# A change to a kernel

A Trainium2 kernel in raw Bass. Each change is traced through the code before it is run; then its result is given, and at the end why.

## The inputs

The reference program's inputs, by name, type and shape:

~~~text
L0_attn_x: float32 [2, 1024, 128]
L0_attn_qkv_w: float32 [384, 128]
L0_attn_qkv_b: float32 [384]
L0_attn_out_w: float32 [128, 128]
L0_attn_out_b: float32 [128]
L0_ffn_ln1_weight: float32 [128]
L0_ffn_ln1_bias: float32 [128]
L0_ffn_ln2_weight: float32 [128]
L0_ffn_ln2_bias: float32 [128]
L0_ffn_qkv_weight: float32 [256, 128]
L0_ffn_proj_weight: float32 [128, 128]
L0_ffn_router_weight: float32 [128, 8]
L0_ffn_moe_w1: float32 [8, 128, 512]
L0_ffn_moe_w2: float32 [8, 512, 128]
~~~

## The kernel

This version passes the check below. Parts that the changes do not touch are left out, as marked.

~~~python
from contextlib import ExitStack
import concourse.bass as bass
from concourse import mybir
F32 = mybir.dt.float32
BF16 = mybir.dt.bfloat16
U32 = mybir.dt.uint32
ALU = mybir.AluOpType
ACT = mybir.ActivationFunctionType
AX = mybir.AxisListType
P = 128
S = 2
N = 1024
D = 128
H = 16
DH = D // H
NB = N // P
NT = S * NB
HALF = N // 2
QUARTER = N // 4
RING = 3
WIDE_RING = 7
TURN_COLS = 32
GROUP = 4
KEPT = 2 * GROUP
SCALE = float(DH) ** -0.5
PARTS = 3
PRODUCTS = PARTS * PARTS * DH
ROW_ALIBI = PRODUCTS
ROW_MAX = ROW_ALIBI + 3 * NB
K_MAX = ROW_MAX
K_EXP = ROW_MAX + PARTS
SLOTS = 4
SAVED = (48, 16, 16, 48)
FIRST = 3
PIECE_BANK = (6, 0, 1, 5, 1, 2, 7, 0)
V_BANK = (2, 7, 6, 0)
TURN_BANK = (4, 5, 3, 4)
W_BANK, LATE_BANK, LAST_BANK = 3, 1, 2
TC = 4
UNITS_C = H // 2
UNITS = NT // TC * UNITS_C
PAIRS_C = UNITS_C // 2
PAIRS = UNITS // 2
HALVES = 2 * UNITS
SPANS = ((0, 4), (4, 4), (8, 4), (12, 2), (14, 2))
BANDS = len(SPANS)
LAST = BANDS - 1
PER_S = 2
FOURS = 24
SMALL = 3
EXPERTS = 8
TOP = 2
CAP = 640
CT = CAP // P
F = 512
FT = F // P
KV = 8
QKV = 256
EPS = 1e-5
LAST_BANKS = (6, 7, 2, 3, 4)
XW = D + 2
TO = D
WEIGHT = D + 1
SMALL_DMAS = 9
WEIGHT_DMAS = 4
FILLS = EXPERTS + TOP * NT // 8
SCATTERS = 2
LAST_GROUPS = ((0, 2), (2, 4), (4, 8), (8, 12), (12, 14), (14, 16))
(RECIP_A, RECIP_B, TURN, PROJECT, HID, STATS0, ROOT0, X1, L1, T1, QKV_MM, SCORE, EXP2, MIX, ATT_T, PROJECT2, HID2,
 STATS2, ROOT2, X2, T2, LOGITS, LESS_MAX, EXP_LOGITS, ROUTE_A, ROUTE_B, RANK, SLOT, SCATTER0, SCATTER1, SCATTER2,
 SCATTER3) = range(32)
STAGES = SCATTER3 + 1
ENTRIES = (PROJECT, T1, QKV_MM, ATT_T, PROJECT2, T2, LOGITS, RANK)
FIRST_AT = {RECIP_A: 3, RECIP_B: 4, TURN: 5, PROJECT: 6, HID: 6, STATS0: 6, ROOT0: 7, X1: 7, L1: 9, T1: 10, QKV_MM: 11,
            SCORE: 11, EXP2: 11, MIX: 11, ATT_T: 11, PROJECT2: 12, HID2: 12, STATS2: 12, ROOT2: 13, X2: 13, T2: 15,
            LOGITS: 16, LESS_MAX: 16, EXP_LOGITS: 17, ROUTE_A: 17, ROUTE_B: 18, RANK: 19, SLOT: 19, SCATTER0: 20,
            SCATTER1: 21, SCATTER2: 22, SCATTER3: 23}
AT = (
    FIRST_AT,
    FIRST_AT,
    {RECIP_A: 3, RECIP_B: 4, TURN: 5, PROJECT: 6, HID: 6, STATS0: 6, ROOT0: 7, X1: 7, L1: 9, T1: 10, QKV_MM: 11,
     SCORE: 11.5, EXP2: 12.25, MIX: 12.5, ATT_T: 13.5, PROJECT2: 14, HID2: 14, STATS2: 14.25, ROOT2: 14.25, X2: 14.5,
     T2: 15.5},
    {RECIP_A: 3, TURN: 3, PROJECT: 4.5, HID: 4.75, STATS0: 4.75, ROOT0: 4.75, X1: 5.25, L1: 6, T1: 6.75, QKV_MM: 7,
     SCORE: 7.25, EXP2: 7.5, MIX: 7.75},
)
TAIL_FIRST = ((LOGITS, 2), (ATT_T, 3))
TAIL = TAIL_FIRST + ((LESS_MAX, 2), (EXP_LOGITS, 2), (PROJECT2, 3), (ROUTE_A, 2), (HID2, 3), (STATS2, 3), (ROOT2, 3),
                     (ROUTE_B, 2), (X2, 3), (RANK, 2), (T2, 3), (RECIP_A, 4), (TURN, 4), (SLOT, 2), (PROJECT, 4),
                     (LOGITS, 3), (HID, 4), (STATS0, 4), (ROOT0, 4), (LESS_MAX, 3), (EXP_LOGITS, 3), (X1, 4),
                     (SCATTER0, 2), (SCATTER1, 2), (ROUTE_A, 3), (L1, 4), (T1, 4), (QKV_MM, 4), (ROUTE_B, 3),
                     (SCATTER2, 2), (SCORE, 4), (RANK, 3), (SCATTER3, 2), (EXP2, 4), (MIX, 4), (ATT_T, 4), (PROJECT2, 4),
                     (SLOT, 3), (HID2, 4), (STATS2, 4), (SCATTER0, 3), (ROOT2, 4), (X2, 4), (T2, 4), (SCATTER1, 3),
                     (LOGITS, 4), (LESS_MAX, 4), (EXP_LOGITS, 4), (ROUTE_A, 4), (ROUTE_B, 4), (RANK, 4), (SLOT, 4),
                     (SCATTER0, 4), (SCATTER1, 4))
def units_of(c):
    return UNITS_C * SPANS[c][1] // TC
def first_unit(c):
    return sum(units_of(k) for k in range(c))
def entries(stage, c):
    return SPANS[c][1] // 2 if stage == QKV_MM else 1
def hooks(half, places=range(4)):
    for place in places:
        for c in range(LAST):
            at = half + place / 4 - 2 * first_unit(c + 1)
            for stage in range(STAGES):
                if AT[c].get(stage, HALVES) == at:
                    yield stage, c
def ring_places():
    exps, late, n, wide = {}, {}, 0, 0
    for half in range(HALVES):
        if half == HALVES - 4:
            wide = n
        for place in range(4):
            for stage, c in hooks(half, (place,)):
                if stage in ENTRIES:
                    late[stage, c] = n
                    n += entries(stage, c)
            if place < 2:
                first = GROUP * (half % 2) + 2 * place
                for j in range(first, first + 2):
                    for e in range(2):
                        exps[half // 2, j, e] = n
                        n += 1
    for stage, c in TAIL:
        if stage in ENTRIES:
            late[stage, c] = n
            n += entries(stage, c)
    return exps, late, wide
EXP_PLACE, LATE_PLACE, WIDE = ring_places()
def ring_of(n):
    return n % RING if n < WIDE else (n - WIDE + RING) % WIDE_RING
def heads_in(m):
    return 4 if m >= FOURS else 2
def head_of(m, e):
    n = heads_in(m)
    u = m % (H // n)
    return 2 * n * (u // 2) + 2 * e + u % 2
def first_block(m):
    return NB // 2 + NB // 4 * ((m - FOURS) // SLOTS) if m >= FOURS else NB // 2 * (m // UNITS_C % 2)
def blocks_in(m):
    return NB // heads_in(m)
TABLES = 2
def loads_of(m):
    if m < FOURS:
        return 5 - 4 * (m == 0) + (m % UNITS_C < SLOTS)
    return (10, 10, 9, 9, 5, 5, 5, 5)[m - FOURS]
def loads_by(m):
    return sum(loads_of(k) for k in range(m % SLOTS, m + 1, SLOTS))
def body(nc, t):
    with ExitStack() as ctx:
        def sb(name, shape, dt=F32):
            return ctx.enter_context(nc.sbuf_tensor(name, shape, dt))
        def sem(name):
            return ctx.enter_context(nc.semaphore(name))
        ps = ctx.enter_context(nc.psum_tensor("ps", [P, 8, 512], F32))
# ... lines 157 to 162 left out
        before, ones = sb("before", [P, P], BF16), sb("ones", [P, P], BF16)
        expert_rank, expert_base = sb("expert_rank", [P, TC * EXPERTS]), sb("expert_base", [P, TC * EXPERTS])
        to_row = sb("to_row", [P, TOP, NT])
        zeros, blank = sb("zeros", [P, 8 * D]), sb("blank", [P, CT, XW])
# ... lines 167 to 172 left out
        k_late = sb("k_late", [P, H // 2, N], BF16)
        parts = k_late[:, 0:6, :].rearrange("p a n -> p (a n)").rearrange("p (y i n) -> p y i n", y=4, i=PARTS)
        v_all = sb("v_all", [P, S * H, NB, DH])
        q_stacks = sb("q_stacks", [K_EXP, SLOTS, N], BF16)
        k_stacks = sb("k_stacks", [K_EXP, SLOTS, 2, N], BF16)
        slope_eye = sb("slope_eye", [P, H, P], BF16)
        v_unit = sb("v_unit", [P, SLOTS, NB, 4, 32])
        distance = sb("distance", [P, P], BF16)
        row_max, max_rest = sb("row_max", [P, 2, NB]), sb("max_rest", [P, 2, NB])
        max_parts, max_turned = sb("max_parts", [P, 2, TURN_COLS], BF16), sb("max_turned", [P, 2, TURN_COLS], BF16)
        no_bits = sb("no_bits", [P, NB])
        probs = sb("probs", [P, KEPT, N])
        out_t = sb("out_t", [P, 2, QUARTER])
        qkv = sb("qkv", [P, NT, QKV])
        x_t = qkv[:, 0:8, :].rearrange("p a n -> p (a n)")
        proj = qkv[:, 8:12, :].rearrange("p (b a) n -> p b (a n)", b=2)
        rest = qkv[:, 12:16, :].rearrange("p (b a) n -> p b (a n)", b=2)
        got = qkv
        heads = sb("heads", [P, 2, 2, 2, QUARTER])
        proj_rest = heads[:].rearrange("p b q k n -> p (b q) (k n)")
        turned = sb("turned", [P, 2, TC * P])
        moved = sb("moved", [P, 2, TC * P])
        hid = sb("hid", [P, 2, TC, D])
        l1 = sb("l1", [P, 2, TC, D])
        prod_mix = sb("prod_mix", [P, 2, TC, 2, D])
        prod, mix = prod_mix[:, 0], prod_mix[:, 1]
        row_of = [sb(f"row_of{k}", [P, NT, XW]) for k in range(TOP)]
        stats = sb("stats", [P, TC, 6])
        mv = [sb(f"mv{i}", [P, NT, 2]) for i in range(3)]
        last_stats = sb("last_stats", [P, NT, 6])
        var_eps = [sb(f"var_eps{i}", [P, NT]) for i in range(4)]
        rstd = [sb(f"rstd{i}", [P, NT]) for i in range(4)]
        shift, normed_var = sb("shift", [P, NT]), sb("normed_var", [P, NT])
        sc, sc_e, sc_p = sb("sc", [P, TC, 2, H]), sb("sc_e", [P, TC, 2, H]), sb("sc_p", [P, TC, 2, H])
        sc_max, sc_sum = sb("sc_max", [P, TC, H]), sb("sc_sum", [P, TC, H])
        logit_in, logit = sb("logit_in", [P, TC, EXPERTS]), sb("logit", [P, TC, EXPERTS])
        lexp, lprob, rest2, cand = (sb(n, [P, TC, EXPERTS]) for n in ("lexp", "lprob", "rest2", "cand"))
        lmax, lsum, best, top_sum = (sb(n, [P, TC]) for n in ("lmax", "lsum", "best", "top_sum"))
        top = [sb(f"top{k}", [P, TC]) for k in range(TOP)]
        hots = sb("hots", [P, TOP, TC * EXPERTS])
        hot = [hots[:, k, :].rearrange("p (a e) -> p a e", e=EXPERTS) for k in range(TOP)]
        hot_any = sb("hot_any", [P, NT, EXPERTS], BF16)
        rank, slot_of, fits = (sb(n, [P, TC * EXPERTS]) for n in ("rank", "slot_of", "fits"))
        picked, slot_f = sb("picked", [P, TOP, TC * EXPERTS]), sb("slot_f", [P, TOP, TC])
        slot_u = [sb(f"slot_u{c}", [P, TOP, w], U32) for c, (_, w) in enumerate(SPANS)]
        minus_half, eps_column, root_of_eps = sb("minus_half", [P, TC]), sb("eps_column", [P, 1]), sb("root_of_eps", [P, 1])
        flat = probs[:].rearrange("p a n -> p (a n)")
        act_t = [flat[:, u * FT * CAP:(u + 1) * FT * CAP].rearrange("p (f n) -> p f n", f=FT) for u in range(2)]
        first_x = 2 * FT * CAP
        x_in = [flat[:, first_x + u * CT * XW:first_x + (u + 1) * CT * XW].rearrange("p (a w) -> p a w", a=CT)
                for u in range(2)]
        first_x_t = first_x + 2 * CT * XW
        x_in_t = [flat[:, first_x_t + u * CAP:first_x_t + (u + 1) * CAP] for u in range(2)]
        y_out = [prod_mix[:, u].rearrange("p b t d -> p (b t d)")[:, 0:CAP].rearrange("p (a d) -> p a d", a=CT)
                 for u in range(2)]
# ... lines 228 to 233 left out
        ld_columns, bq_ready, b_added = sem("ld_columns"), sem("bq_ready"), sem("b_added")
# ... lines 235 to 254 left out
        den_inverse, heads_kept, hid_ready, hid2_ready = (
            sem("den_inverse"), sem("heads_kept"), sem("hid_ready"), sem("hid2_ready"))
# ... lines 257 to 261 left out
        sc_ready, sc_exp, att_ready = sem("sc_ready"), sem("sc_exp"), sem("att_ready")
        rows_ready, base_ready = sem("rows_ready"), sem("base_ready")
        logit_less_max, exp_ready, hot_ready, slots_ready = (
            sem("logit_less_max"), sem("exp_ready"), sem("hot_ready"), sem("slots_ready"))
# ... lines 266 to 278 left out
        E_ = EXPERTS
        block = ctx.enter_context(nc.Block())
        def width(c):
            return SPANS[c][1]
        def tiles(c):
            return range(SPANS[c][0], SPANS[c][0] + width(c))
        def chunk(c):
            return slice(SPANS[c][0], SPANS[c][0] + width(c))
        def rows_of(a, c):
            return a[:, chunk(c), :].rearrange("p a d -> p (a d)")
        def inverses_by(c):
            return sum(width(k) // 2 for k in range(c + 1))
        def keys(m, e):
            if m < FOURS:
                return k_stacks[:, m % SLOTS, e, :]
            k = 4 * (m % SLOTS) + e
            return k_late[:, k, :] if k < H // 2 else k_stacks[:, (k - H // 2) // 2, k % 2, :]
        def queries(m, e):
            n = N // heads_in(m)
            return q_stacks[:, m % SLOTS, n * e:n * (e + 1)]
        def max_pair(k):
            first_bank = RING + 2 * (k % 2)
            return ps[:, first_bank:first_bank + 2, :]
        ps_o = ps[:, 7, 0:QUARTER]
        def turn_of(m):
            return m // SLOTS + 1
        def piece(y):
            s, k = y // 4, y % 4
            return s, (0, 1, 1, 0)[k], (0, 0, 1, 1)[k]
        def late_piece(y):
            return proj[:, 1, :] if y == FIRST else proj_rest[:, y - FIRST - 1, :]
        def first_copies(y, e):
            c, half = piece(y)[1:]
            rows = slice(DH * head_of(0, e), DH * head_of(0, e) + DH)
            for i in range(PARTS):
                to = slice(PARTS * DH * i, PARTS * DH * (i + 1))
                if c == 0:
                    yield (q_stacks[to, 0, HALF * e:HALF * (e + 1)],
                           parts[rows, y, i, :].unsqueeze(1).broadcast_to([DH, PARTS, HALF]))
                else:
                    yield k_stacks[to, 0, e, HALF * half:HALF * (half + 1)], parts[rows, y, :, :]
        def fetch_group(eng, g):
            lo, hi = LAST_GROUPS[g]
            eng.dma_start(got[:, lo:hi, :], yt.rearrange("(a p k) d -> p a (k d)", p=P, k=TOP)[:, lo:hi, :]
                          ).then_inc(fetched[g], 16)
        def shared(g):
            return LAST_GROUPS[g][1] - LAST_GROUPS[g][0] < TC and g > 1
        def each_expert(eng, body):
            body(0, 0)
            with eng.Fori(0, (E_ - 4) // 2) as turn:
                for u in (1, 2):
                    body(turn * 2 + u, u % 2)
            for e in range(E_ - 3, E_):
                body(e, e % 2)
        def has(e, ahead):
            return not isinstance(e, int) or e + ahead < E_
        @block.sync
        def _(sp):
# ... lines 337 to 347 left out
            def first_stack(y):
                sp.wait_ge(q3_ready, y + 1)
                for out, src in first_copies(y, 1):
                    sp.dma_start(out, src).then_inc(loaded_direct, 16)
            def stack_of_four(m, rows):
                k = m % SLOTS
                if k < 2:
                    return k_late[rows, 4 * k:4 * (k + 1), :]
                return k_stacks[rows, 2 * (k - 2):2 * (k - 1), :, :].rearrange("r k e n -> r (k e) n")
# ... lines 357 to 389 left out
            def load_max(m):
                b = m % 2
                sp.wait_ge(max_swapped, m + 1)
                sp.dma_start(max_dram[b], max_turned[:, b, :]).then_inc(max_saved[b], 16)
                sp.wait_ge(max_saved[b], 16 * (m // 2) + 16)
                sp.dma_start(q_stacks[ROW_MAX:K_EXP, m % SLOTS, :].rearrange("a (i b r) -> a i b r", i=NB, b=4),
                             max_dram[b].rearrange("(b a i) r -> a i b r", b=4, a=4)[0:PARTS]
                             ).then_inc(max_loaded[m % SLOTS], 16)
            def send_out(p):
                sp.wait_ge(o_kept, p + 1)
                sp.dma_start(out_dram[p].rearrange("r a n -> a r n"), out_t[:, p % 2, :]).then_inc(out_sent[p % 2], 16)
# ... lines 401 to 442 left out
            def load_w(e, u):
                one = bass.ds(e, 1)
                sp.dma_start(w1[u][:], t["w1"][one].rearrange("o h f -> (o h) f")).then_inc(w_loaded[u], 16)
                sp.dma_start(w2[u][:], t["w2"][one].rearrange("o (a p) h -> p (o a) h", p=P)).then_inc(w_loaded[u], 16)
            def load_x(e, u):
                sp.dma_start(x_in[u], xd.rearrange("(e a p) w -> e p a w", a=CT, p=P)[bass.ds(e, 1)]
                             .rearrange("o p a w -> (o p) a w")).then_inc(x_loaded[u], 16)
# ... lines 450 to 452 left out
            def body(e, u):
                if has(e, 2):
                    sp.wait_ge(e_kept, e + 1)
                    load_x(e + 2, u)
                    sp.wait_ge(y_full, e + 1)
                    load_w(e + 2, u)
# ... lines 459 to 471 left out
        def _(pool):
# ... lines 473 to 493 left out
            for y in range(3):
                pool.wait_ge(q3_ready, y + 1)
                for out, src in first_copies(y, 0):
                    pool.dma_start(out, src).then_inc(first_loaded, 16)
            def split_rest(y):
                s, c, half = piece(y)
# ... lines 500 to 519 left out
            def copy_v(m):
                slot, r, first, n = m % SLOTS, m % 2, m // (2 * UNITS_C) * H + head_of(m, 0), heads_in(m)
                pool.tensor_copy(v_unit[:, slot, :, 0:n, DH * r:DH * (r + 1)],
                                 v_all[:, first:first + 2 * n - 1:2, :, :].rearrange("p e j d -> p j e d")
                                 ).then_inc(v_copied, 1)
            def split_max(m):
                b = m % 2
                src, rst, out = row_max[:, b, :], max_rest[:, b, :], max_parts[:, b, :]
                pool.wait_ge(mx_used, NB * m + NB)
                if m >= 2:
                    pool.wait_ge(max_swapped, m - 1)
                pool.tensor_tensor(out[:, 0:NB], src, no_bits[:], ALU.add).then_inc(split, 1)
                pool.wait_ge(split, 3 * m + 1)
                pool.tensor_tensor(rst, src, out[:, 0:NB], ALU.subtract).then_inc(split, 1)
                pool.wait_ge(split, 3 * m + 2)
                pool.tensor_tensor(out[:, NB:2 * NB], rst, no_bits[:], ALU.add).then_inc(split, 1)
                pool.wait_ge(split, 3 * m + 3)
                pool.tensor_tensor(out[:, 2 * NB:3 * NB], rst, out[:, NB:2 * NB], ALU.subtract).then_inc(max_split, 1)
            def fetch(m):
# ... lines 539 to 585 left out
                if m == UNITS_C:
                    pool.wait_ge(small_loaded, 16 * SMALL_DMAS)
                    for k in range(TOP):
                        pool.tensor_copy(row_of[k][:, :, TO], to_row[:, k, :]).then_inc(rows_ready, 1)
            def inverse_root(i, src, c):
                pool.wait_ge(var_ready[src], c + 1)
                if c == 0:
                    pool.wait_ge(half_set, 2)
                pool.tensor_scalar(var_eps[i][:, chunk(c)], mv[src][:, chunk(c), 1], EPS, None,
                                   ALU.add).then_inc(var_raised[i], 1)
                pool.wait_ge(var_raised[i], c + 1)
                pool.tensor_tensor(rstd[i][:, chunk(c)], var_eps[i][:, chunk(c)], minus_half[:, 0:width(c)],
                                   ALU.pow).then_inc(rstd_ready[i], 1)
            def root_of_normed(c):
                mine = (slice(None), chunk(c))
                for k in range(2):
                    pool.wait_ge(rstd_ready[0] if k == 0 else unit_var, c + 1)
                    pool.tensor_tensor(normed_var[mine], mv[0][:, chunk(c), 1] if k == 0 else normed_var[mine],
                                       rstd[0][mine], ALU.mult).then_inc(unit_var if k == 0 else normed_var_ready, 1)
                pool.wait_ge(normed_var_ready, c + 1)
                pool.tensor_scalar(var_eps[1][mine], normed_var[mine], EPS, None, ALU.add).then_inc(var_raised[1], 1)
                pool.wait_ge(var_raised[1], c + 1)
                pool.tensor_tensor(rstd[1][mine], var_eps[1][mine], minus_half[:, 0:width(c)], ALU.pow).then_inc(rstd_ready[1], 1)
            def late(stage, c):
# ... lines 610 to 614 left out
                if stage == HID and c < SMALL:
                    pool.wait_ge(ring_read, LATE_PLACE[PROJECT, c] + 1)
                    pool.tensor_tensor(hid[:, b].rearrange("p a d -> p (a d)"),
                                       rows_of(x_tok, c), moved[:, b, :],
# ... lines 619 to 628 left out
                if stage == HID2 and c < PER_S:
                    pool.wait_ge(ring_read, LATE_PLACE[PROJECT2, c] + 1)
                    pool.wait_ge(x1_ready, c + 1)
                    pool.tensor_tensor(hid[:, b].rearrange("p a d -> p (a d)"),
# ... lines 633 to 636 left out
                if stage == X2:
# ... lines 638 to 646 left out
                    pool.tensor_tensor(rows_of(x_tok, c),
                                       rows_of(x_tok, c),
                                       hid[:, b, 0:width(c)].rearrange("p a d -> p (a d)"), ALU.add).then_inc(base_ready, 1)
                if SCATTER0 <= stage <= SCATTER3:
                    if stage == SCATTER0:
# ... lines 652 to 685 left out
            def body(e, u):
                for a in range(CT):
                    if e == E_ - 1:
                        pool.wait_ge(tile_kept, a + 1)
                    elif a == 0:
                        pool.wait_ge(y_kept, e + 1)
                    pool.indirect_dma_start(
                        out=yt, out_offset=bass.IndirectOffsetOnAxis(ap=y_to[u][:, a:a + 1], axis=0),
                        in_=y_out[u][:, a, :], in_offset=None, bounds_check=TOP * NT * P - 1,
                        oob_is_err=False).then_inc(y_sent[u], 16)
# ... lines 696 to 698 left out
        def _(pe):
            def turn_tokens(g):
                pe.wait_ge(ld_x[g], 16)
                for j in range(4):
                    mm = pe.transpose(ps[:, TURN_BANK[g], j * P:(j + 1) * P], x_tok[:, 4 * g + j, :], ident[:])
                mm.then_inc(x_turned, 1)
            def project(y):
                s, c, half = piece(y)
                g = s * 2 + half
                pe.matmul(ps[:, PIECE_BANK[y], :], w_t[:, c, :], x_t[:, g * 512:(g + 1) * 512],
                          start=True, stop=True).then_inc(qk_ready, 1)
            def project_v(g):
                for j in range(4):
                    tile = 4 * g + j
                    mm = pe.matmul(ps[:, V_BANK[g], j * P:(j + 1) * P], x_t[:, tile * P:(tile + 1) * P], w_t[:, 2, :],
                                   start=True, stop=True)
                mm.then_inc(v_ready, 1)
# ... lines 716 to 755 left out
            def scores(out, lhs, rhs, m, e, at):
                mm = pe.matmul(out, lhs, rhs, start=True, stop=at is None)
                if at is not None:
                    mm = pe.matmul(out[:, at:at + P], slope_eye[:, head_of(m, e), :], distance[:], start=False, stop=True)
                return mm
            def max_half(m, i, h):
                k, e = NB * m + i, i // blocks_in(m)
                blk = first_block(m) + i % blocks_in(m)
                if h == 0 and k >= 2:
                    pe.wait_ge(mx_used, k - 1)
                mm = scores(max_pair(k)[:, h, :], q_stacks[0:K_MAX, m % SLOTS, P * i:P * (i + 1)],
                            keys(m, e)[0:K_MAX, HALF * h:HALF * (h + 1)], m, e, P * (blk % 4) if blk // 4 == h else None)
                if h == 1:
                    mm.then_inc(mx_full, 1)
            def ring_bank(n):
                if RING <= n < WIDE:
                    pe.wait_ge(ring_read, n - RING + 1)
                elif n == WIDE:
                    pe.wait_ge(mx_used, NB * UNITS)
                elif n >= WIDE + WIDE_RING - RING:
                    pe.wait_ge(ring_read, max(WIDE, n - WIDE_RING + 1))
                return ps[:, ring_of(n), :]
            def exp_half(m, j, e):
                n, per = N // heads_in(m), heads_in(m) // 2
                out, at = ring_bank(EXP_PLACE[m, j, e]), P * (j - first_block(m))
                for i in range(per):
                    mm = scores(out[:, n * i:n * (i + 1)], keys(m, per * e + i)[0:K_EXP, P * j:P * (j + 1)],
                                queries(m, per * e + i)[0:K_EXP], m, per * e + i, at if 0 <= at < n else None)
                mm.then_inc(ring_full, 1)
# ... lines 785 to 800 left out
            def late(stage, c):
# ... lines 802 to 815 left out
                if stage == QKV_MM:
                    pe.wait_ge(ring_read, LATE_PLACE[T1, c] + 1)
                    for j in range(w):
                        if j % 2 == 0:
# ... lines 820 to 832 left out
                if stage == PROJECT2:
                    pe.wait_ge(ring_read, LATE_PLACE[ATT_T, c] + 1)
                    out = ring_bank(n)
                    for j in range(w):
                        mm = pe.matmul(out[:, j * P:(j + 1) * P], turned[:, b, j * P:(j + 1) * P], wp_t[:],
                                       start=True, stop=True)
                if stage == T2:
                    pe.wait_ge(x2_ready, c + 1)
                    out = ring_bank(n)
                    for j, a in enumerate(tiles(c)):
                        mm = pe.transpose(out[:, j * P:(j + 1) * P], row_of[0][:, a, 0:D], ident[:])
                if stage == LOGITS:
                    if c == 0:
                        pe.wait_ge(small_loaded, 16 * SMALL_DMAS)
                    pe.wait_ge(ring_read, LATE_PLACE[T2, c] + 1)
                    out = ring_bank(n)
                    for j in range(w):
                        mm = pe.matmul(out[:, j * EXPERTS:(j + 1) * EXPERTS], turned[:, b, j * P:(j + 1) * P],
                                       router[:], start=True, stop=True)
                if stage == RANK:
                    pe.wait_ge(hot_ready, c + 1)
                    out = ring_bank(n)[:, 0:w * EXPERTS]
# ... lines 855 to 904 left out
            values(UNITS - 1, 1, HALVES)
            for stage, c in TAIL[len(TAIL_FIRST):]:
                late(stage, c)
            def turn_x(e, u):
                pe.wait_ge(x_loaded[u], (e // 2 + 1) * 16 if isinstance(e, int) else (e - u) * 8 + 16)
                if not (isinstance(e, int) and e < 1):
                    pe.wait_ge(e_kept, e)
                for a in range(CT):
                    mm = pe.transpose(ps[:, a // 4, (a % 4) * P:(a % 4 + 1) * P], x_in[u][:, a, 0:D], ident[:])
                mm.then_inc(e_turned, 1)
            def up(e, u):
                pe.wait_ge(e_kept, e + 1)
                if not (isinstance(e, int) and e < 2):
                    pe.wait_ge(w_loaded[u], e // 2 * 32 if isinstance(e, int) else (e - u) * 16)
                for f in range(FT):
                    if not (isinstance(e, int) and e == 0 and f < 2):
                        pe.wait_ge(h_kept, e * FT + (f - 1))
                    for h in range(2):
                        mm = pe.matmul(ps[:, 2 + 2 * (f % 2) + h, 0:CAP // 2], w1[u][:, f * P:(f + 1) * P],
                                       x_in_t[u][:, h * CAP // 2:(h + 1) * CAP // 2], start=True, stop=True)
                    mm.then_inc(h_full, 1)
            def down(e, u):
                if not (isinstance(e, int) and e < 1):
                    pe.wait_ge(y_kept, e)
                for f in range(FT):
                    pe.wait_ge(h_kept, e * FT + (f + 1))
                    for a in range(CT):
                        mm = pe.matmul(ps[:, 6 + a // 4, (a % 4) * P:(a % 4 + 1) * P],
                                       act_t[u][:, f, a * P:(a + 1) * P], w2[u][:, f, :],
                                       start=(f == 0 and a % 4 == 0), stop=(f == FT - 1 and a in (3, CT - 1)))
                mm.then_inc(y_full, 1)
# ... lines 936 to 939 left out
            def down_last(e, u):
                pe.wait_ge(h_kept, e * FT + FT)
                pe.wait_ge(y_kept, e)
                for a in range(CT):
                    for f in range(FT):
                        mm = pe.matmul(ps[:, LAST_BANKS[a], 0:P], act_t[u][:, f, a * P:(a + 1) * P], w2[u][:, f, :],
                                       start=(f == 0), stop=(f == FT - 1))
                    mm.then_inc(tile_full, 1)
            def body(e, u):
                if has(e, 1):
                    turn_x(e + 1, 1 - u)
                if isinstance(e, int) and e == E_ - 1:
                    down_last(e, u)
                    return
                down(e, u)
                if has(e, 1):
                    up(e + 1, 1 - u)
            each_expert(pe, body)
        @block.scalar
        def _(act):
# ... lines 960 to 976 left out
            def save(y):
                s, c, half = piece(y)
                cols = slice(half * 512, (half + 1) * 512)
                if c == 0:
                    for b, ready in enumerate((q1_ready, q2_ready, q3_ready)):
                        act.wait_ge(ready, y + 1)
                        act.dma_start(q_dram[s, :, b, :, cols], parts[:, y % 4, b, :]).then_inc(parts_saved[y % 4], 16)
                else:
                    act.wait_ge(q3_ready, y + 1)
                    act.dma_start(k_dram[s, :, :, :, cols].rearrange("h d p n -> (h d) p n"),
                                 parts[:, y % 4, :, :]).then_inc(parts_saved[y % 4], 16)
            def second_part(y):
                act.wait_ge(r1_ready, y + 1)
                act.copy(parts[:, y % 4, 1, :], rest[:, y % 2, :]).then_inc(q2_ready, 1)
# ... lines 991 to 1018 left out
            def exponent(m, j, e):
                n, k = EXP_PLACE[m, j, e], NB * m + j
                act.wait_ge(ring_full, n + 1)
                if e == 0 and k >= KEPT:
                    act.wait_ge(pv_done, k - KEPT + 1)
                act.activation(probs[:, k % KEPT, HALF * e:HALF * (e + 1)], ps[:, ring_of(n), :],
                               ACT.Exp).then_inc(ring_read, 1)
            def keep_out(p):
                act.wait_ge(pv_done, NB * (2 * p + 2))
                if p >= 2:
                    act.wait_ge(out_sent[p % 2], 16 * (p // 2))
                act.copy(out_t[:, p % 2, :], ps_o).then_inc(o_kept, 1)
            def late(stage, c):
                b, w = c % 2, width(c)
                if stage == L1:
                    act.wait_ge(x1_ready, c + 1)
                    act.wait_ge(rstd_ready[1], c + 1)
                    for j, a in enumerate(tiles(c)):
                        last = act.activation(l1[:, b, j, :], x_tok[:, a, :], ACT.Identity, scale=rstd[1][:, a:a + 1])
                    last.then_inc(l1_ready, 1)
                if stage == EXP2 and c >= PER_S:
                    act.wait_ge(sc_ready, c - PER_S + 1)
                    act.activation(sc_e[:, 0:w], sc[:, 0:w], ACT.Exp, scale=SCALE).then_inc(sc_exp, 1)
                if stage == EXP_LOGITS:
                    act.wait_ge(logit_less_max, c + 1)
                    act.activation(lexp[:, 0:w], logit[:, 0:w], ACT.Exp).then_inc(exp_ready, 1)
# ... lines 1045 to 1048 left out
                bank = ps[:, ring_of(n), 0:w * P]
                if stage in (PROJECT, PROJECT2):
                    act.copy(moved[:, b, 0:w * P], bank).then_inc(ring_read, 1)
                if stage == T1:
                    if c == 0:
                        act.wait_ge(small_loaded, 16 * SMALL_DMAS)
                    act.activation(turned[:, b, 0:w * P], bank, ACT.Identity, bias=ln[:, 1:2],
                                   scale=ln[:, 0:1]).then_inc(ring_read, 1)
                if stage == QKV_MM:
                    for h in range(w // 2):
                        act.wait_ge(ring_full, n + h + 1)
                        first = tiles(c)[2 * h]
                        act.copy(qkv[:, first:first + 2, :].rearrange("p b n -> p (b n)"),
                                 ps[:, ring_of(n + h), :]).then_inc(ring_read, 1)
                if stage == ATT_T:
                    act.copy(turned[:, b, 0:w * P], bank).then_inc(ring_read, 1)
                if stage == T2:
                    act.activation(turned[:, b, 0:w * P], bank, ACT.Identity, bias=ln[:, 3:4],
                                   scale=ln[:, 2:3]).then_inc(ring_read, 1)
                if stage == LOGITS:
                    act.copy(logit_in[:, 0:w].rearrange("p a e -> p (a e)"), bank[:, 0:w * EXPERTS]).then_inc(ring_read, 1)
                if stage == RANK:
                    act.copy(rank[:, 0:w * EXPERTS], bank[:, 0:w * EXPERTS]).then_inc(ring_read, 1)
            for m in range(UNITS):
# ... lines 1073 to 1084 left out
            keep_out(PAIRS - 1)
            for stage, c in TAIL:
                late(stage, c)
            def body(e, u):
                for f in range(FT):
                    act.wait_ge(h_full, e * FT + (f + 1))
                    if not (isinstance(e, int) and e < 2) and f == 0:
                        act.wait_ge(y_full, e - 1)
                    act.activation(act_t[u][:, f, :].rearrange("p (h n) -> p h n", h=2),
                                   ps[:, 2 + 2 * (f % 2):4 + 2 * (f % 2), 0:CAP // 2],
                                   ACT.Gelu).then_inc(h_kept, 1)
# ... lines 1096 to 1105 left out
            for g in range(len(LAST_GROUPS) + 1):
                if g < len(LAST_GROUPS):
                    lo, hi = LAST_GROUPS[g]
                    act.wait_ge(last_var, g + 1)
                    act.activation(var_eps[3][:, lo:hi], mv[2][:, lo:hi, 1], ACT.Sqrt,
                                   bias=eps_column[:, 0:1]).then_inc(last_root, 1)
                if g > 0:
# ... lines 1113 to 1119 left out
        def _(dve):
# ... lines 1121 to 1125 left out
            def keep_turned(g):
                dve.wait_ge(x_turned, g + 1)
                dve.tensor_copy(x_t[:, g * 512:(g + 1) * 512], ps[:, TURN_BANK[g], :]).then_inc(x_kept[g], 1)
# ... lines 1129 to 1131 left out
            def third_part(y):
                dve.wait_ge(q2_ready, y + 1)
                dve.wait_ge(r1_ready, y + 1)
                dve.tensor_tensor(parts[:, y % 4, 2, :], rest[:, y % 2, :], parts[:, y % 4, 1, :],
                                  ALU.subtract).then_inc(q3_ready, 1)
            def second_left(y):
                dve.wait_ge(q1_ready, y + 1)
                if y >= 2:
                    dve.wait_ge(q3_ready, y - 1)
                dve.tensor_tensor(rest[:, y % 2, :], proj[:, y % 2, :], parts[:, y % 4, 0, :],
                                  ALU.subtract).then_inc(r1_ready, 1)
            def keep_v(g):
                s, blk = g // 2, 4 * (g % 2)
                dve.wait_ge(v_ready, g + 1)
                for a in range(4):
                    last = dve.tensor_tensor(
                        v_all[:, s * H:(s + 1) * H, blk + a, :],
                        ps[:, V_BANK[g], a * P:(a + 1) * P].rearrange("p (h d) -> p h d", h=H),
                        bias_all[:, :, 2, :], ALU.add)
                last.then_inc(v_kept, 1)
            for y in range(FIRST):
                second_left(y)
                if y >= 1:
                    third_part(y - 1)
            third_part(FIRST - 1)
            dve.wait_ge(ld_bias, 16)
            for g in range(4):
                keep_v(g)
            def reduce_row(m, i):
                k = NB * m + i
                dve.wait_ge(mx_full, k + 1)
                dve.tensor_reduce(row_max[:, m % 2, i:i + 1], max_pair(k).rearrange("p a n -> p (a n)"),
                                  AX.X, ALU.max).then_inc(mx_used, 1)
            def swap_max(m):
                b = m % 2
                dve.wait_ge(max_split, m + 1)
                if m >= 2:
                    dve.wait_ge(max_saved[b], 16 * (m // 2))
                dve.transpose(max_turned[:, b, :], max_parts[:, b, :]).then_inc(max_swapped, 1)
            n = [0]
            def done(ins):
                n[0] += 1
                ins.then_inc(chain, 1)
                dve.wait_ge(chain, n[0])
            def norm_stats(i, src, c):
                for j in range(width(c)):
                    last = dve.bn_stats(stats[:, j, :], src[:, j, :])
                done(last)
                for j, a in enumerate(tiles(c)):
                    last = dve.bn_aggr(mv[i][:, a, :], stats[:, j, :])
                last.then_inc(var_ready[i], 1)
            def head_cols(c, pos, lo):
                first = tiles(c)[0] - NB * (1 - pos)
                return qkv[:, first:first + width(c), :].rearrange("p b (g c) -> p b g c", g=KV)[:, :, :, lo:lo + DH]
            def query_head(a, pos, r):
                return a[:, :, pos, :].rearrange("p b (g r d) -> p b r g d", g=KV, r=2)[:, :, r]
            def top_one(k, left, w):
                bc = lambda a: a[:, 0:w].unsqueeze(2).broadcast_to([P, w, EXPERTS])
                order = expert_rank[:].rearrange("p (a e) -> p a e", e=EXPERTS)[:, 0:w]
                done(dve.tensor_reduce(top[k][:, 0:w], left[:, 0:w], AX.X, ALU.max))
                done(dve.tensor_tensor(cand[:, 0:w], left[:, 0:w], bc(top[k]), ALU.is_equal))
                done(dve.tensor_tensor(cand[:, 0:w], cand[:, 0:w], order, ALU.mult))
                done(dve.tensor_reduce(best[:, 0:w], cand[:, 0:w], AX.X, ALU.max))
                done(dve.tensor_tensor(hot[k][:, 0:w], order, bc(best), ALU.is_equal))
            def late(stage, c):
                b, w = c % 2, width(c)
                x_rows = rows_of(x_tok, c)
                hid_rows = hid[:, b, 0:w].rearrange("p a d -> p (a d)")
                if stage in (RECIP_A, RECIP_B):
                    q = stage - RECIP_A
                    if q == 0:
                        dve.wait_ge(heads_loaded, 16 * (c + 1 + (c == LAST)))
                    den = heads[:, b, q, 1, :]
                    dve.reciprocal(den, den).then_inc(den_inverse, 1)
                if stage == TURN and c >= SMALL:
                    dve.wait_ge(den_inverse, inverses_by(c))
                    dve.tensor_tensor(turned[:, b, 0:QUARTER], heads[:, b, 0, 0, :], heads[:, b, 0, 1, :],
                                      ALU.mult).then_inc(heads_kept, 1)
                if stage == HID and c >= SMALL:
                    dve.wait_ge(ring_read, LATE_PLACE[PROJECT, c] + 1)
                    dve.wait_ge(b_added, 1)
                    dve.tensor_tensor(hid_rows, x_rows, moved[:, b, 0:w * P], ALU.add).then_inc(hid_ready, 1)
                if stage == STATS0:
                    dve.wait_ge(hid_ready, c + 1)
                    norm_stats(0, hid[:, b], c)
                if stage == X1 and c >= SMALL:
                    dve.wait_ge(rstd_ready[0], c + 1)
                    for j, a in enumerate(tiles(c)):
                        last = dve.tensor_scalar(x_tok[:, a, :], hid[:, b, j, :], mv[0][:, a, 0:1], rstd[0][:, a:a + 1],
                                                 ALU.subtract, ALU.mult)
                    last.then_inc(x1_ready, 1)
                if stage == SCORE and c >= PER_S:
                    dve.wait_ge(ring_read, LATE_PLACE[QKV_MM, c] + entries(QKV_MM, c))
                    for pos in range(2):
                        for r in range(2):
                            last = dve.tensor_tensor(query_head(prod[:, 0:w], pos, r), head_cols(c, 1, DH * r),
                                                     head_cols(c, pos, 16), ALU.mult)
                    done(last)
                    done(dve.tensor_reduce(sc[:, 0:w].rearrange("p b t h -> p (b t h)"),
                                           prod[:, 0:w].rearrange("p b t (h d) -> p (b t h) d", h=H), AX.X, ALU.add))
                    done(dve.tensor_tensor(sc_max[:, 0:w], sc[:, 0:w, 0, :], sc[:, 0:w, 1, :], ALU.max))
                    dve.tensor_tensor(sc[:, 0:w], sc[:, 0:w], sc_max[:, 0:w].unsqueeze(2).broadcast_to([P, w, 2, H]),
                                      ALU.subtract).then_inc(sc_ready, 1)
                if stage == MIX and c >= PER_S:
                    dve.wait_ge(sc_exp, c - PER_S + 1)
                    done(dve.tensor_tensor(sc_sum[:, 0:w], sc_e[:, 0:w, 0, :], sc_e[:, 0:w, 1, :], ALU.add))
                    done(dve.reciprocal(sc_sum[:, 0:w], sc_sum[:, 0:w]))
                    done(dve.tensor_tensor(sc_p[:, 0:w], sc_e[:, 0:w],
                                           sc_sum[:, 0:w].unsqueeze(2).broadcast_to([P, w, 2, H]), ALU.mult))
# ... lines 1241 to 1246 left out
                    dve.tensor_tensor(l1[:, b, 0:w], mix[:, 0:w, 0, :], mix[:, 0:w, 1, :], ALU.add).then_inc(att_ready, 1)
                if stage == HID2 and c >= PER_S:
                    dve.wait_ge(ring_read, LATE_PLACE[PROJECT2, c] + 1)
                    dve.wait_ge(x1_ready, c + 1)
                    dve.tensor_tensor(hid_rows, x_rows, moved[:, b, 0:w * P], ALU.add).then_inc(hid2_ready, 1)
                if stage == STATS2:
                    dve.wait_ge(hid2_ready, c + 1)
                    norm_stats(1, hid[:, b], c)
                if stage == X2 and c >= PER_S:
                    dve.wait_ge(rstd_ready[2], c + 1)
                    for j, a in enumerate(tiles(c)):
                        last = dve.tensor_scalar(row_of[0][:, a, 0:D], hid[:, b, j, :], mv[1][:, a, 0:1],
                                                 rstd[2][:, a:a + 1], ALU.subtract, ALU.mult)
                    last.then_inc(x2_ready, 1)
                if stage == LESS_MAX:
                    dve.wait_ge(ring_read, LATE_PLACE[LOGITS, c] + 1)
                    done(dve.tensor_reduce(lmax[:, 0:w], logit_in[:, 0:w], AX.X, ALU.max))
                    dve.tensor_tensor(logit[:, 0:w], logit_in[:, 0:w], lmax[:, 0:w].unsqueeze(2).broadcast_to(
                        [P, w, EXPERTS]), ALU.subtract).then_inc(logit_less_max, 1)
                if stage == ROUTE_A:
                    if c == 0:
                        dve.wait_ge(small_loaded, 16 * SMALL_DMAS)
# ... lines 1269 to 1274 left out
                    done(dve.scalar_tensor_tensor(out=rest2[:, 0:w], in0=hot[0][:, 0:w], scalar=-2.0, in1=lprob[:, 0:w],
                                                  op0=ALU.mult, op1=ALU.add))
                if stage == ROUTE_B:
                    top_one(1, rest2, w)
                    dve.tensor_tensor(hot_any[:, chunk(c), :], hot[0][:, 0:w], hot[1][:, 0:w], ALU.add).then_inc(hot_ready, 1)
                    done(dve.tensor_tensor(top_sum[:, 0:w], top[0][:, 0:w], top[1][:, 0:w], ALU.add))
                    done(dve.reciprocal(top_sum[:, 0:w], top_sum[:, 0:w]))
                    for k in range(TOP):
                        dve.tensor_tensor(row_of[k][:, chunk(c), WEIGHT], top[k][:, 0:w], top_sum[:, 0:w], ALU.mult)
                if stage == SLOT:
                    we = w * EXPERTS
                    dve.wait_ge(ring_read, LATE_PLACE[RANK, c] + 1)
                    done(dve.tensor_tensor(slot_of[:, 0:we], rank[:, 0:we], expert_base[:, 0:we], ALU.add))
                    done(dve.scalar_tensor_tensor(out=fits[:, 0:we], in0=rank[:, 0:we], scalar=float(CAP),
# ... lines 1289 to 1296 left out
            for m in range(-2, UNITS):
                for i in range(NB):
# ... lines 1299 to 1302 left out
                    if i % GROUP == GROUP - 1 and m >= 0:
                        for stage, c in hooks(2 * m + i // GROUP):
                            late(stage, c)
            for stage, c in TAIL:
                late(stage, c)
            def keep_x(e, u):
                dve.wait_ge(e_turned, e + 1)
                if not (isinstance(e, int) and e < 2):
                    dve.wait_ge(h_full, e * FT - FT)
                    dve.wait_ge(y_kept, e - 1)
                dve.tensor_copy(columns[u][:], x_in[u][:, :, TO:XW])
                dve.tensor_scalar(x_in_t[u], ps[:, 0:2, :].rearrange("p a n -> p (a n)")[:, 0:CAP],
                                  ln[:, 2:3], ln[:, 3:4], ALU.mult, ALU.add).then_inc(e_kept, 1)
            def keep_y(e, u):
                dve.wait_ge(y_full, e + 1)
                if not (isinstance(e, int) and e < 2):
                    dve.wait_ge(y_sent[u], (e - u) * (16 * CT // 2))
                dve.wait_ge(e_kept, e + 1)
                dve.tensor_copy(y_to[u][:], columns[u][:, :, 0])
                for a in range(CT):
                    last = dve.tensor_scalar(y_out[u][:, a, :], ps[:, 6 + a // 4, (a % 4) * P:(a % 4 + 1) * P],
                                             columns[u][:, a, 1:2], None, ALU.mult)
                last.then_inc(y_kept, 1)
# ... lines 1326 to 1340 left out
            for a in range(CT):
                dve.wait_ge(tile_full, a + 1)
                dve.tensor_scalar(y_out[u][:, a, :], ps[:, LAST_BANKS[a], 0:P], columns[u][:, a, 1:2], None,
                                  ALU.mult).then_inc(tile_kept, 1)
            dve.wait_ge(base_ready, BANDS)
            for g in range(len(LAST_GROUPS) + 1):
                if g < len(LAST_GROUPS):
# ... lines 1348 to 1353 left out
                    for a in range(lo, hi):
                        last = dve.bn_stats(last_stats[:, a, :], x_tok[:, a, :])
                    done(last)
                    for a in range(lo, hi):
                        last = dve.bn_aggr(mv[2][:, a, :], last_stats[:, a, :])
                    last.then_inc(last_var, 1)
                if g > 0:
                    lo, hi = LAST_GROUPS[g - 1]
                    dve.wait_ge(last_root, g)
                    done(dve.reciprocal(rstd[3][:, lo:hi], var_eps[3][:, lo:hi]))
                    dve.scalar_tensor_tensor(out=shift[:, lo:hi], in0=mv[2][:, lo:hi, 0], scalar=-1.0,
                                             in1=rstd[3][:, lo:hi], op0=ALU.mult, op1=ALU.mult).then_inc(last_scale, 1)
                    if shared(g - 1):
                        dve.wait_ge(last_var, g)
                        a = hi - 1
                        dve.tensor_scalar(x_tok[:, a, :], x_tok[:, a, :], mv[2][:, a, 0:1], rstd[3][:, a:a + 1],
                                          ALU.subtract, ALU.mult).then_inc(normed_rest, 1)
def constants():
    import numpy as np
    def bf16_bits(a):
        return (np.asarray(a, np.float32).view(np.uint32) >> 16).astype(np.uint16)
# ... lines 1375 to 1386 left out
    return {
# ... lines 1388 to 1394 left out
        "c_experts": np.stack([np.tile(EXPERTS - experts_, TC),
                               np.tile(CAP * experts_ - EXPERTS * CAP, TC)]).astype(np.float32),
# ... lines 1397 to 1399 left out
def program(nc, t):
    t["q_dram"] = nc.dram_tensor("q_dram", [S, H, PARTS, DH, N], BF16).ap()
    t["k_dram"] = nc.dram_tensor("k_dram", [S, H, DH, PARTS, N], BF16).ap()
    t["out_dram"] = nc.dram_tensor("out_dram", [PAIRS, 2 * DH, 8, QUARTER], F32).ap()
    t["max_dram"] = nc.dram_tensor("max_dram", [2, P, TURN_COLS], BF16).ap()
    t["xd"] = nc.dram_tensor("xd", [EXPERTS * CAP, XW], F32).ap()
    t["yt"] = nc.dram_tensor("yt", [TOP * NT * P, D], F32).ap()
    body(nc, t)
NAMES = {
# ... lines 1409 to 1413 left out
def kernel(**inputs):
# ... lines 1415 to 1420 left out
    for short, value in {**named, **constants()}.items():
        a = _np.ascontiguousarray(value)
        arrays[f"in_{short}"] = a
        ap = nc.dram_tensor(f"in_{short}", a.shape, mybir.dt.from_np(a.dtype), kind="ExternalInput").ap()
        t[short] = ap.bitcast(BF16) if a.dtype == _np.uint16 else ap
    t["out"] = nc.dram_tensor("out_0", [S, N, D], F32, kind="ExternalOutput").ap()
# ... lines 1427 to 1429 left out
~~~

## The check

Each version is built for the chip and then run in the instruction-level simulator with its race detector on. The run must end, and the outputs must be finite and agree with the reference within bounds. A version can fail by a data race, a semaphore race, a deadlock, NaN or inf, wrong values, a read of memory that it has not written, or a refusal by the build. The simulator fills memory that was never written with NaN and refuses most reads of bytes that still belong to an earlier tile.

## Change 1, to the kernel above

~~~diff
--- before.py
+++ after.py
@@ -81,18 +81,17 @@
     {RECIP_A: 3, RECIP_B: 4, TURN: 5, PROJECT: 6, HID: 6, STATS0: 6, ROOT0: 7, X1: 7, L1: 9, T1: 10, QKV_MM: 11,
      SCORE: 11.5, EXP2: 12.25, MIX: 12.5, ATT_T: 13.5, PROJECT2: 14, HID2: 14, STATS2: 14.25, ROOT2: 14.25, X2: 14.5,
      T2: 15.5},
-    {RECIP_A: 3, TURN: 3, PROJECT: 4.5, HID: 4.75, STATS0: 4.75, ROOT0: 4.75, X1: 5.25, L1: 6, T1: 6.75, QKV_MM: 7,
-     SCORE: 7.25, EXP2: 7.5, MIX: 7.75},
+    {RECIP_A: 3, TURN: 3, PROJECT: 4.5, HID: 4.75, STATS0: 4.75, ROOT0: 4.75, X1: 5.25, L1: 6},
 )
-TAIL_FIRST = ((LOGITS, 2), (ATT_T, 3))
-TAIL = TAIL_FIRST + ((LESS_MAX, 2), (EXP_LOGITS, 2), (PROJECT2, 3), (ROUTE_A, 2), (HID2, 3), (STATS2, 3), (ROOT2, 3),
-                     (ROUTE_B, 2), (X2, 3), (RANK, 2), (T2, 3), (RECIP_A, 4), (TURN, 4), (SLOT, 2), (PROJECT, 4),
-                     (LOGITS, 3), (HID, 4), (STATS0, 4), (ROOT0, 4), (LESS_MAX, 3), (EXP_LOGITS, 3), (X1, 4),
-                     (SCATTER0, 2), (SCATTER1, 2), (ROUTE_A, 3), (L1, 4), (T1, 4), (QKV_MM, 4), (ROUTE_B, 3),
-                     (SCATTER2, 2), (SCORE, 4), (RANK, 3), (SCATTER3, 2), (EXP2, 4), (MIX, 4), (ATT_T, 4), (PROJECT2, 4),
-                     (SLOT, 3), (HID2, 4), (STATS2, 4), (SCATTER0, 3), (ROOT2, 4), (X2, 4), (T2, 4), (SCATTER1, 3),
-                     (LOGITS, 4), (LESS_MAX, 4), (EXP_LOGITS, 4), (ROUTE_A, 4), (ROUTE_B, 4), (RANK, 4), (SLOT, 4),
-                     (SCATTER0, 4), (SCATTER1, 4))
+TAIL_FIRST = ((LOGITS, 2), (T1, 3))
+TAIL = TAIL_FIRST + ((LESS_MAX, 2), (EXP_LOGITS, 2), (QKV_MM, 3), (ROUTE_A, 2), (SCORE, 3), (EXP2, 3), (ROUTE_B, 2),
+                     (MIX, 3), (RANK, 2), (ATT_T, 3), (RECIP_A, 4), (TURN, 4), (PROJECT2, 3), (PROJECT, 4), (SLOT, 2),
+                     (HID2, 3), (HID, 4), (STATS0, 4), (ROOT0, 4), (STATS2, 3), (X1, 4), (ROOT2, 3), (L1, 4), (X2, 3),
+                     (T1, 4), (T2, 3), (QKV_MM, 4), (LOGITS, 3), (LESS_MAX, 3), (EXP_LOGITS, 3), (SCATTER0, 2),
+                     (SCATTER1, 2), (ROUTE_A, 3), (SCORE, 4), (EXP2, 4), (SCATTER2, 2), (MIX, 4), (ROUTE_B, 3), (ATT_T, 4),
+                     (PROJECT2, 4), (RANK, 3), (HID2, 4), (STATS2, 4), (SCATTER3, 2), (ROOT2, 4), (SLOT, 3), (X2, 4),
+                     (SCATTER0, 3), (T2, 4), (SCATTER1, 3), (LOGITS, 4), (LESS_MAX, 4), (EXP_LOGITS, 4), (ROUTE_A, 4),
+                     (ROUTE_B, 4), (RANK, 4), (SLOT, 4), (SCATTER0, 4), (SCATTER1, 4))
 def units_of(c):
     return UNITS_C * SPANS[c][1] // TC
 def first_unit(c):
~~~

### Trace

1. The diff, in order.
   - `AT[3]` loses T1, QKV_MM, SCORE, EXP2 and MIX of band 3. These touched ring PSUM banks, `turned`, `qkv`, `prod_mix`, `sc*`, `l1[:, 1]`.
   - `TAIL_FIRST` swaps ATT_T 3 for T1 3, one ring entry each.
   - `TAIL` gains those five stages and is re-interleaved. Bands 2 and 4 use `b = 0`, band 3 uses `b = 1`. Among the single buffers are `sc*`, `prod_mix`, `stats`, `logit*`, `lexp`, `hots`, `rank`. No buffer, semaphore, shape or operand is new.

2. Is every stage still emitted once? `units_of` gives 8, 8, 8, 4, 4, so `first_unit(4)` is 28 and band 3 has offset 56. Its last hook, L1 at 6, falls at half 62 of 64. The tail then lists band 3 from T1 through SCATTER1, with SCORE, EXP2, MIX, ATT_T, PROJECT2 and HID2 among them. Band 2 runs LOGITS to SCATTER3, and band 4 runs RECIP_A to SCATTER1. No name is lost or doubled.

3. Does the PSUM ring shift? `if half == HALVES - 4: wide = n` samples at half 60. The moved T1 and QKV_MM were at 62.75 and 63, so `WIDE` is unchanged. `entries(QKV_MM, 3)` is 1, so the total is unchanged too. Indices come from the same `TAIL`, and `ring_bank` waits `ring_read >= max(WIDE, n - WIDE_RING + 1)`. PE issues T1 3 inside the final `values`, while ACT drains it after `keep_out(PAIRS - 1)`. T1 3 needs L1 3, which is a hook at half 62, so this is not a cycle. The other dependencies point backwards in the list: X2 3 after ROOT2 3, T2 3 after X2 3, LOGITS 3 after T2 3. No deadlock is seen.

4. Do bands 3 and 4 collide in the attention scratch? DVE order is SCORE 3, MIX 3, SCORE 4, MIX 4. SCORE 4 rewrites `sc` after MIX 3 met `dve.wait_ge(sc_exp, c - PER_S + 1)`, which is 2, and that increment is EXP2 3 having read `sc`. EXP2 4 waits `sc_ready >= 3`, which DVE raises after MIX 3's `done` chain. `prod` and `mix` stay on DVE, and `done` waits stand between band 3's reads of them and band 4's writes. This closes.

5. Is `turned[:, 0]` still needed by LOGITS 2 when TURN 4 writes it? LESS_MAX 2 waits `ring_read` for LOGITS 2, and it precedes TURN 4 on DVE. The matmul has then finished. Band 3's chain T1, QKV_MM, ATT_T, PROJECT2 in `turned[:, 1]` is serial.

6. Router scratch: `hots` of band 2 is used up to SLOT 2, which stands before ROUTE_A 3; SLOT 3 stands before ROUTE_A 4. For `logit_in`, ACT passes `logit_less_max >= 3` in EXP_LOGITS 2 before LOGITS 3 writes. For `logit`, ROUTE_A 2 stands before LESS_MAX 3, although its wait for `exp_ready` lies in the omitted lines. `rank` is rewritten by RANK 3 only after `hot_ready >= 4`, from ROUTE_B 3, which follows SLOT 2. These orders hold.

7. `moved[:, 0]`: HID2 2 read it on DVE, and `hid2_ready` was awaited in STATS2 2 before X2 2. PROJECT 4 needs TURN 4, later on DVE. The rewrite is ordered.

8. `hid[:, 0]` has another reader. In stage X2 the pool block runs `pool.tensor_tensor(rows_of(x_tok, c), rows_of(x_tok, c), hid[:, b, 0:w]..., ALU.add).then_inc(base_ready, 1)`. The quoted operand is `hid[:, b, 0:width(c)]`. For band 2 that is `hid[:, 0]` at hook 14.5 + 48 = half 62.5. The next writer is HID 4 on DVE: `dve.tensor_tensor(hid_rows, x_rows, moved[:, b, 0:w * P], ALU.add)`, with `b = 0`, `w = 2`. Columns of tiles 0 and 1 overlap. What orders the Pool read before that DVE write?

9. HID 4's own waits are `ring_read` for PROJECT 4 and `b_added >= 1`. Neither names Pool's X2 2; `base_ready` is awaited by DVE only as `BANDS`, at the very end.

10. In the old list the edge was indirect. ROOT2 3 followed X2 2 on Pool, and DVE's X2 3 did `dve.wait_ge(rstd_ready[2], c + 1)`, which is 4, before HID 4. Pool raises that count only in ROOT2 3. The Trainium skill's GPSIMD page warns that consecutive Pool instructions are not a barrier between Q7 cores, but each core works its 16 partitions in program order, and the instruction completes when all eight are done.

11. In the new list the order is (HID2, 3), (HID, 4), (STATS0, 4), (ROOT0, 4), (STATS2, 3), (X1, 4), (ROOT2, 3), (L1, 4), (X2, 3). DVE therefore reaches HID 4 before any wait on ROOT2 3. The DVE tail waits before it are LESS_MAX 2 (`ring_read`), ROUTE_A 2 (its lines partly omitted), SCORE 3 (`ring_read`), MIX 3 (`sc_exp`), RECIP_A 4 (`heads_loaded`), TURN 4 (`den_inverse`, raised by DVE for this band), SLOT 2 (`ring_read`), HID2 3 (`x1_ready` 4, raised by DVE itself).

12. Could ACT or PE carry Pool's progress instead? ACT's L1 3 waits `rstd_ready[1] >= 4`, which Pool raised at ROOT0 3, half 56 + 4.75 = 60.75, ahead of X2 2 at 62.5. L1 4 comes after HID 4 in the list. The printed PE stages PROJECT2, T2, LOGITS and RANK wait on ACT or DVE results. ROOT2 2, at 62.25, also precedes X2 2. No printed edge covers the read.

13. The remaining doubt is `load_heads`, left out: were its band 4 DMAs issued after an awaited Pool X2 2, `heads_loaded` would carry the order. The omitted lines of Pool's X2 and of PE's PROJECT could matter likewise. Nothing printed shows this.

14. `stats` now goes STATS0 4, then STATS2 3. Both are on DVE, with `done(last)` between `bn_stats` and `bn_aggr`, and their counters `var_ready[0]` and `var_ready[1]` keep band order. This closes.

15. Weighing: stages, ring, router and attention scratch hold. The one fault is `hid[:, 0]`: DVE's HID 4 may overwrite what Pool's X2 2 still reads, because the reordering put HID 4 ahead of X2 3's wait on `rstd_ready[2]`. In time the read probably ends well before, so values may stay right, yet a race detector judges the missing order. The forecast is a data race, with the omitted lines as the doubt.

Verdict before the run: it fails with a data race (chance of passing: 25 in 100).

### Result

The version failed with a data race.

~~~text
RaceCondition: Single-core race (core 0)
WRITE(hid) without proper synchronization with prior op READ(hid) which is Pool instruction #332, but this WRITE is only synchronized with Pool instructions through #330.
Prior Instruction I-1178 :  PL TensorTensor wait:S[hid2_ready]>=3 out=[dt.float32@x_tok_set+1024:[[2048, 128], [1, 512]]] in=[dt.float32@x_tok_set+1024:[[2048, 128], [1, 512]], dt.float32@hid_set:[[1024, 128], [1, 512]]] op=AluOpType.add  update:S[base_ready]++1
Current Instruction I-8441 : DVE TensorTensor wait:S[b_added]>=1 out=[dt.float32@hid_set:[[1024, 128], [1, 256]]] in=[dt.float32@x_tok_set+1792:[[2048, 128], [1, 256]], dt.float32@moved_set:[[1024, 128], [1, 256]]] op=AluOpType.add  update:S[hid_ready]++1
~~~

## Trying a fix

Steps 8 to 11 found this. Prior I-1178 is Pool #332, band 2's X2 reading 512 columns of `hid`; current I-8441 is band 4's HID writing 256. DVE's coverage ends at Pool #330. HID needs `base_ready` at 3, or generally `c - 1`, keeping the new order.

~~~diff
--- before.py
+++ after.py
@@ -1210,4 +1210,5 @@
                     dve.wait_ge(ring_read, LATE_PLACE[PROJECT, c] + 1)
                     dve.wait_ge(b_added, 1)
+                    dve.wait_ge(base_ready, c - 1)
                     dve.tensor_tensor(hid_rows, x_rows, moved[:, b, 0:w * P], ALU.add).then_inc(hid_ready, 1)
                 if stage == STATS0:
~~~

X2 raises `base_ready` once per band, so HID 4 waits for three increments and HID 3 for two. The next increment needs a later DVE statistics stage, so it cannot race with the wait. Both awaited X2 stages stand earlier in the schedule, so no cycle appears. The remaining risks are `stats`, rewritten by STATS2 3 straight after STATS0 4's `bn_aggr` reads it, and the left-out lines. Passing is likely. Chance of passing: 85 in 100.

The patched version failed with a data race.

~~~text
RaceCondition: Single-core race (core 0)
WRITE(stats) without proper synchronization with prior op READ(stats) which is DVE instruction #498, but this WRITE is only synchronized with DVE instructions through #497.
Prior Instruction I-8448 : DVE BNStatsAggregate wait:S[chain]>=85 out=[dt.float32@mv0_set+28:[[32, 128], [1, 2]]] in=[dt.float32@stats_set:[[24, 128], [1, 6]]] 
Current Instruction I-8451 : DVE BNStats wait:S[hid2_ready]>=4 out=[dt.float32@stats_set:[[24, 128], [1, 6]]] in=[dt.float32@hid_set+512:[[1024, 128], [1, 128]]] 
~~~

### A second try, on top of the first

The race on `hid` is gone and another, which it hid, now shows. I-8448, DVE #498, is the `bn_aggr` of STATS0 4 for tile 14 (`mv0_set+28`), reading `stats`. I-8451 is STATS2 3's first `bn_stats`, on `hid_set+512`, overwriting it. Its wait, `hid2_ready >= 4`, was met by HID2 3, ahead of STATS0 4, so DVE is covered only through #497. Step 14 relied on `done(last)`, but that separates writes from reads inside one call; after the last `bn_aggr` nothing waits. The new `TAIL` puts (STATS0, 4), (ROOT0, 4), (STATS2, 3), and ROOT0 is Pool's, so no DVE wait lies between. The reads must be complete before the next call. A wait at the end of `norm_stats` on the count its last `bn_aggr` raises, `var_ready[i]`, protects every pair.

~~~diff
--- before.py
+++ after.py
@@ -1180,4 +1180,5 @@
                     last = dve.bn_aggr(mv[i][:, a, :], stats[:, j, :])
                 last.then_inc(var_ready[i], 1)
+                dve.wait_ge(var_ready[i], c + 1)
             def head_cols(c, pos, lo):
                 first = tiles(c)[0] - NB * (1 - pos)
~~~

Each `norm_stats(i, ..., c)` raises `var_ready[i]` once in band order, so `c + 1` is exact, already issued by DVE itself and free of any cycle; the next increment follows the wait. It covers both `bn_aggr` reads of `stats`. The other DVE scratch reuses, of `lmax`, `top`, `mix` and `sc`, have a `done` or a round trip between them. Left-out lines could still hide a third race, but passing is likely. Chance of passing: 86 in 100.

The patched version passed the check.

The run after the first try bears out the `base_ready` wait, since the `hid` race is gone; the pass confirms both waits together, though the patched version was not run on a chip. They remove both reported races and keep the reordering. The `hid` wait orders two engines. The `stats` pair stands in DVE's one in-order queue, so the second wait is shown only to satisfy the check; whether a chip would meet that fault is not shown. Every `norm_stats` call now waits for its own `bn_aggr`, even where a later `done` would do. Try 2's "no DVE wait lies between" is false: `dve.wait_ge(hid2_ready, c + 1)` does, without covering those reads.

## Why change 1 failed

For `hid`, the order used to be indirect: DVE's X2 3 waited for `rstd_ready[2]` at 4 before HID 4, and Pool raises that count in ROOT2 3, after X2 2. The Trainium skill's overview gives the rule: engines synchronize only through semaphores, and unsynchronized access to shared memory is a hazard. On the chip the values could therefore be wrong, though the Pool add probably ends early; not run.

For `stats`, the second message gives the rule: the check wants an earlier read completed before DVE's own overwrite, and queue order alone does not satisfy it. In the old `TAIL`, STATS2 3 came first and STATS0 4 later, with ROUTE_B 2's `done` calls between them. Before STATS2 4 stood those of LESS_MAX 3. Each `done` waits for a later DVE instruction and so covered the `bn_aggr` reads ahead of it. Change 1 made the two statistics stages neighbours, with only Pool's ROOT0 4 listed between.

The trace in hindsight. Steps 8 to 12 decided the first fault. No printed step names the lost cover for the second: step 14 is wrong, since it says that `stats` closes and the run after the first try reports that very pair. Its `done(last)` comes before `bn_aggr`, and `var_ready` in band order is a count that DVE raised but did not await. Step 15 is wrong for the same reason where it calls `hid[:, 0]` the one fault. Step 11's list leaves out HID2 3's `ring_read` wait, which ACT raises. Recounted: X2 2 at 48 + 14.5 = 62.5, ROOT2 2 at 62.25, ROOT0 3 at 60.75; all stand. Step 13's doubts about `load_heads`, Pool's X2 and PE's PROJECT are settled: none of them orders the `hid` pair. Step 6 rests partly on omitted ROUTE_A lines.

To carry over. When a reordered schedule changes what stands between the reads of a reused tile and its next write, whichever of them moved, list every instruction that still reads the old contents, on the writer's own engine too. Check that a wait or an explicit drain ahead of the write covers each one's completion, including waits that belonged to stages now placed elsewhere.
